# A change to a kernel

A Trainium2 kernel in raw Bass. Each change is traced through the code before it is run; then its result is given, and at the end why.

## The inputs

From the reference program:

~~~python
kernel_name = 'mk_macaron_d2_jaxref_r4_87f14c'
~~~

The reference program's inputs, by name, type and shape:

~~~text
L0_attn_x: float32 [4, 1024, 256]
L0_attn_W_qkv: float32 [768, 256]
L0_attn_W_o: float32 [256, 256]
L0_ffn_W_router: float32 [256, 4]
L0_ffn_W1: float32 [4, 256, 1024]
L0_ffn_b1: float32 [4, 1024]
L0_ffn_Wo: float32 [1024, 256]
L0_ffn_bo: float32 [256]
L0_ffn_ln_gamma: float32 [256]
L0_ffn_ln_beta: float32 [256]
L1_attn_Wqkv: float32 [256, 768]
L1_attn_bqkv: float32 [768]
L1_attn_gamma_q: float32 [256]
L1_attn_beta_q: float32 [256]
L1_attn_gamma_k: float32 [256]
L1_attn_beta_k: float32 [256]
L1_attn_Wo: float32 [256, 256]
L1_attn_bo: float32 [256]
L1_ffn_w_gate: float32 [704, 256]
L1_ffn_w_up: float32 [704, 256]
L1_ffn_w_down: float32 [256, 704]
~~~

## The kernel

This version passes the check below. Parts that the changes do not touch are left out, as marked.

~~~python
from contextlib import ExitStack
import concourse.bass as bass
from concourse import mybir
F32 = mybir.dt.float32
BF16 = mybir.dt.bfloat16
I32 = mybir.dt.int32
U32 = mybir.dt.uint32
ALU = mybir.AluOpType
ACT = mybir.ActivationFunctionType
AX = mybir.AxisListType
P = 128
BATCH, SEQ, D = 4, 1024, 256
TOKENS = BATCH * SEQ
TILES = TOKENS // P
BT = SEQ // P
KD = D // P
HEADS, HD = 16, 16
HG = 4
GROUPS = HEADS // HG
ITS = BATCH * GROUPS
EXPERTS, INNER = 4, 1024
KI = INNER // P
SLOTS = TILES + EXPERTS - 1
FI = 704
KF = -(-FI // P)
BLOCK = 16
LN_EPS = 1e-5
# ... lines 28 to 30 left out
SROWS = HD * len(QROWS)
def pipeline(eng, n, stages, unroll=2, loop=True):
    deepest = max(stage[0] for stage in stages)
    head = -(-(deepest + 2) // unroll) * unroll
    tail = n - n % unroll
    def step(s, static, phase):
        for k, stage, *every in stages:
            p = (phase - k) % unroll
            if (not static or 0 <= s - k < n) and (not every or p % every[0] == 0):
                stage(s - k, p)
    for s in range(min(head, n + deepest)):
        step(s, True, s % unroll)
    if not loop:
        tail = head
    elif tail > head:
        with eng.Fori(head, tail - unroll + 1, unroll) as s:
            for u in range(unroll):
                step(s + u if u else s, False, u)
    for s in range(max(tail, head), n + deepest):
        step(s, True, s % unroll)
def reuse(eng, sem, t, per=1, back=2):
    if not isinstance(t, int) or t >= back:
        eng.wait_ge(sem, (t - back + 1) * per)
class Chain:
    def __init__(self, eng, sem, per, pause=None, tiles=1):
        self.eng, self.sem, self.per, self.pause, self.tiles = eng, sem, per, pause, tiles
    def at(self, t):
        self.base, self.n = t * self.per, 0
        return self
    def done(self, ins):
        self.n += 1
        assert self.n <= self.per * self.tiles
        ins.then_inc(self.sem, 1)
    def link(self, ins):
        self.done(ins)
        self.eng.wait_ge(self.sem, self.base + self.n)
    def end(self):
        assert self.n == self.per * self.tiles, self.n
# ... lines 69 to 71 left out
def take_moments(dve, c, x, stats, moments, eps):
    dve.memset(c.pause, 0.0)
    c.link(dve.bn_stats(stats, x))
    dve.memset(c.pause, 0.0)
    c.link(dve.bn_aggr(moments, stats))
    c.done(dve.tensor_scalar(moments[:, 1:2], moments[:, 1:2], eps, None, ALU.add))
# ... lines 78 to 88 left out
def setup_phase(nc, st, sem):
    made, zeroed = sem("setup_made"), sem("setup_zeroed")
    loaded, filled = st.weights_loaded, st.slots_filled
    with nc.Block() as block:
        @block.sync
        def _(sp):
            x = st.x_in.rearrange("(t p) d -> p t d", p=P)
            for q in range(4):
                sp.dma_start(st.X[:, q * 8:q * 8 + 8, :], x[:, q * 8:q * 8 + 8, :]).then_inc(st.x_loaded[q], 16)
            sp.dma_start(st.w_router[:], st.router_in.rearrange("(k p) e -> p k e", p=P)).then_inc(loaded, 16)
            for row, src in ((st.bo_moe, st.bo_in), (st.gamma, st.gamma_in), (st.beta, st.beta_in)):
                sp.dma_start(row[:], src.partition_broadcast(P)).then_inc(loaded, 16)
            for w, src in ((st.wo_attn, st.wo_attn_in),):
                sp.dma_start(w[:], src.rearrange("(g p) d -> p g d", p=P)).then_inc(loaded, 16)
            sp.dma_start(st.w_qkv[:], st.qkv_in.rearrange("(k p) d -> p k d", p=P)).then_inc(loaded, 16)
# ... lines 104 to 111 stand in the diff
            pool.memset(st.ident_bf[:], 0.0).then_inc(made, 1)
            pool.memset(st.ones[:], 1.0).then_inc(made, 1)
            pool.memset(st.upper[:], 1.0).then_inc(made, 1)
            pool.memset(st.hide_k_after_q[:], 0.0).then_inc(made, 1)
            pool.memset(st.hide_q_before_k[:], 0.0).then_inc(made, 1)
            pool.memset(st.pick_sum[:], 0.0).then_inc(made, 1)
# ... lines 118 to 134 left out
            pool.iota(st.iota_i[:], pattern=[[1, SLOTS]], base=0, channel_multiplier=0).then_inc(made, 1)
# ... lines 136 to 139 left out
        def _(dve):
            dve.memset(st.zeros[:], 0.0).then_inc(zeroed, 1)
def route_phase(nc, st, sem, tag, after_attention):
    normed, turned, evacuated = sem(tag + "normed"), sem(tag + "turned"), sem(tag + "evacuated")
    moment, rooted = sem(tag + "moment"), sem(tag + "rooted")
# ... lines 145 to 147 left out
    counted, sorting, placed, scattered = (sem(tag + n) for n in ("counted", "sorting", "placed", "scattered"))
    x_ready, halved = sem(tag + "x_ready"), sem(tag + "halved")
    MOMENTS = 4 if after_attention else 3
    with ExitStack() as ctx:
        sb = lambda n, s, d=F32: ctx.enter_context(nc.sbuf_tensor(tag + n, s, d))
        ps = lambda n, s, d=F32: ctx.enter_context(nc.psum_tensor(tag + n, s, d))
        xn = [sb(f"xn{i}", [P, D]) for i in (0, 1)]
        stats = [sb(f"stats{i}", [P, 6]) for i in (0, 1)]
        moments = [sb(f"moments{i}", [P, 2]) for i in (0, 1)]
        rstd = [sb(f"rstd{i}", [P, 1]) for i in (0, 1)]
        xnT = [sb(f"xnT{i}", [P, KD, P]) for i in (0, 1)]
# ... lines 159 to 167 left out
        filled = sb("filled", [P, EXPERTS, TILES])
# ... lines 169 to 178 left out
        fp4 = fp4_weights(nc, st, sem, ctx, psA) if after_attention else None
        block = ctx.enter_context(nc.Block())
        @block.sync
        def _(sp):
            if after_attention:
                with sp.Fori(0, BATCH) as b:
                    with sp.Fori(0, BT - 1, 2) as pair:
                        for p in (0, 1):
                            sp.wait_ge(ot_used, b * BT + pair + p + 1)
                            src = st.attn_t[b, :, :, bass.ds((pair + p) * P, P)]
                            sp.dma_start(ot[p][:], src.rearrange("g p q -> p g q")).then_inc(ot_in[p], 16)
# ... lines 190 to 196 left out
        def _(dve):
            chain = Chain(dve, moment, MOMENTS, st.pause[:])
            def measure(t, p):
                c = chain.at(t)
                reuse(dve, rooted, t)
                if not after_attention:
                    dve.wait_ge(x_ready, t + 1)
                else:
                    dve.wait_ge(projected, t + 1)
                    c.link(dve.tensor_tensor(st.X[:, t, :], psA[p][:, 0:D], st.X[:, t, :], ALU.add))
                take_moments(dve, c, st.X[:, t, :], stats[p][:], moments[p][:], LN_EPS)
                c.end()
            def norm(t, p):
                dve.wait_ge(rooted, t + 1)
                reuse(dve, turned, t)
                reuse(dve, kept, t)
                normalize(dve, xn[p][:], st.X[:, t, :], moments[p][:], rstd[p][:]).then_inc(normed, 1)
# ... lines 214 to 220 stand in the diff
            s.link(dve.tensor_tensor(hit[:].rearrange("p e t -> p t e"), logits[:],
                                     best[:].unsqueeze(2).broadcast_to([P, TILES, EXPERTS]), ALU.is_ge))
            s.done(dve.tensor_copy(onehot[:, 0, :], hit[:, 0, :]))
            s.link(dve.tensor_scalar(left[:], hit[:, 0, :], -1.0, 1.0, ALU.mult, ALU.add))
            for e in range(1, EXPERTS):
# ... lines 226 to 230 left out
            s.done(dve.tensor_copy(rank[:].rearrange("p e t -> p (e t)"), psN[:, 0:ET]))
            s.link(dve.tensor_copy(total[:].rearrange("p e t -> p (e t)"), psN[:, ET:2 * ET]))
            for e in range(EXPERTS):
                s.done(dve.tensor_tensor_scan(running[:, e, :], st.ones[:, 0:TILES], total[:, e, :], 0.0,
                                              ALU.mult, ALU.add))
# ... lines 236 to 245 left out
            for e in range(EXPERTS):
                base = rank[:, e, :]
                ins = dve.scalar_tensor_tensor(out=filled[:, e, :], in0=first[:, e:e + 1].broadcast_to([P, TILES]),
# ... lines 249 to 269 left out
        def _(act):
            def evacuate(t, p):
                act.wait_ge(turned, t + 1)
                reuse(act, logit, t)
                act.activation(xnT[p][:].rearrange("p k q -> p (k q)"), psT[p][:, 0:D],
                               ACT.Copy).then_inc(evacuated, 1)
            pipeline(act, TILES, [(0, evacuate)])
            if after_attention:
                fp4.scalar(act)
        @block.gpsimd
        def _(pool):
            def root(t, p):
                pool.wait_ge(moment, MOMENTS * (t + 1))
                reuse(pool, normed, t)
                pool.tensor_tensor(rstd[p][:], moments[p][:, 1:2], st.minus_half[:], ALU.pow).then_inc(rooted, 1)
            def keep(t, p):
                pool.wait_ge(normed, t + 1)
                pool.tensor_copy(XN[:, t, :], xn[p][:]).then_inc(kept, 1)
# ... lines 288 to 294 stand in the diff
            pool.wait_ge(scattered, 16 * TILES)
        @block.tensor
        def _(pe):
            def project(t, p):
                pe.wait_ge(ot_in[p], 8 * (t - p) + 16)
                reuse(pe, moment, t, MOMENTS)
                for g in range(GROUPS):
                    mm = pe.matmul(psA[p][:, 0:D], ot[p][:, g, :], st.wo_attn[:, g, :],
                                   start=g == 0, stop=g == GROUPS - 1)
                mm.then_inc(projected, 1)
                pe.wait_ge(projected, t + 1)
                pe.sem_inc(ot_used, 1)
            def turn(t, p):
                pe.wait_ge(normed, t + 1)
                reuse(pe, evacuated, t)
# ... lines 310 to 312 left out
            def router(t, p):
                pe.wait_ge(evacuated, t + 1)
                reuse(pe, logit_out, t)
                for k in range(KD):
                    mm = pe.matmul(psL[p][:, 0:EXPERTS], xnT[p][:, k, :], st.w_router[:, k, :],
                                   start=k == 0, stop=k == KD - 1)
                mm.then_inc(logit, 1)
            if after_attention:
# ... lines 321 to 328 stand in the diff
            pe.matmul(psN[:, ET:2 * ET], st.ones[:], oh, start=True, stop=True).then_inc(counted, 1)
            if after_attention:
                fp4.tensor(pe)
def expert_phase(nc, st, sem, tag):
    names = ("turned evacuated up biased gelu gturned gevac down out rooted normed scaled").split()
    turned, evacuated, up, biased, gelu, gturned, gevac, down, out, rooted, normed, scaled = (sem(tag + n) for n in names)
    x_in = [sem(tag + f"x_in{i}") for i in (0, 1)]
    r_in = [sem(tag + f"r_in{i}") for i in (0, 1)]
    stored = [sem(tag + f"stored{i}") for i in (0, 1)]
    w_in = sem(tag + "w_in")
    OUT, SCALE = 5, 2
    with ExitStack() as ctx:
        sb = lambda n, s, d=F32: ctx.enter_context(nc.sbuf_tensor(tag + n, s, d))
        ps = lambda n, s, d=F32: ctx.enter_context(nc.psum_tensor(tag + n, s, d))
# ... lines 343 to 351 left out
        stats = [sb(f"stats{i}", [P, 6]) for i in (0, 1)]
        moments = [sb(f"moments{i}", [P, 2]) for i in (0, 1)]
# ... lines 354 to 360 left out
        def _(sp):
            sp.dma_start(w1[:], st.w1_in.rearrange("(k p) i -> p k i", p=P)).then_inc(w_in, 16)
            def load(t, p):
                reuse(sp, turned, t)
                sp.dma_start(xs[p][:], st.sorted_x[bass.ds(t * P, P), :]).then_inc(x_in[p], 16)
            def load_residual(t, p):
                reuse(sp, out, t, OUT)
                sp.dma_start(xr[p][:], st.sorted_x[bass.ds(t * P, P), :]).then_inc(r_in[p], 16)
            def store(t, p):
                sp.wait_ge(scaled, SCALE * (t + 1))
                sp.dma_start(st.sorted_y[bass.ds(t * P, P), :], yo[p][:]).then_inc(stored[p], 16)
            pipeline(sp, SLOTS, [(0, load), (2, load_residual), (5, store)])
            sp.wait_ge(stored[0], 16 * ((SLOTS + 1) // 2))
            sp.wait_ge(stored[1], 16 * (SLOTS // 2))
        @block.tensor
        def _(pe):
            pe.wait_ge(w_in, 16)
            def turn(t, p):
# ... lines 379 to 383 left out
            def up_proj(t, p):
                pe.wait_ge(evacuated, t + 1)
# ... lines 386 to 407 left out
        def _(act):
            def evacuate(t, p):
                act.wait_ge(turned, t + 1)
                reuse(act, up, t)
                act.activation(xsT[p][:].rearrange("p k q -> p (k q)"), psT[p][:, 0:D],
                               ACT.Copy).then_inc(evacuated, 1)
            def activate(t, p):
                act.wait_ge(biased, t + 1)
                reuse(act, gturned, t)
                act.activation(g[p][:], hb[p][:], ACT.Gelu).then_inc(gelu, 1)
            def evacuate_gelu(t, p):
                act.wait_ge(gturned, t + 1)
                reuse(act, down, t)
                act.activation(gT[p][:].rearrange("p k q -> p (k q)"), psG[:], ACT.Copy).then_inc(gevac, 1)
            pipeline(act, SLOTS, [(0, evacuate), (1, activate), (2, evacuate_gelu)])
        @block.vector
        def _(dve):
            chain = Chain(dve, out, OUT, st.pause[:])
            def bias(t, p):
# ... lines 427 to 429 left out
                dve.tensor_tensor(hb[p][:], psH[:], st.b1[:, bass.ds(e * INNER, INNER)], ALU.add).then_inc(biased, 1)
# ... lines 431 to 440 left out
            def norm(t, p):
                dve.wait_ge(rooted, t + 1)
                normalize(dve, y[p][:], y[p][:], moments[p][:], rstd[p][:]).then_inc(normed, 1)
            pipeline(dve, SLOTS, [(1, bias), (3, finish), (4, norm)])
        @block.gpsimd
        def _(pool):
            chain = Chain(pool, scaled, SCALE)
            def root(t, p):
                pool.wait_ge(out, OUT * (t + 1))
                reuse(pool, normed, t)
                pool.tensor_tensor(rstd[p][:], moments[p][:, 1:2], st.minus_half[:], ALU.pow).then_inc(rooted, 1)
            def scale(t, p):
                c = chain.at(t)
                pool.wait_ge(normed, t + 1)
                if not isinstance(t, int) or t >= 2:
                    pool.wait_ge(stored[p], 8 * (t - p))
                c.link(pool.tensor_tensor(yo[p][:], y[p][:], st.gamma[:], ALU.mult))
                c.done(pool.tensor_tensor(yo[p][:], yo[p][:], st.beta[:], ALU.add))
                c.end()
            pipeline(pool, SLOTS, [(0, root), (1, scale)])
class Gather:
    def __init__(self, st, sem, tag, group):
        self.st, self.group, self.arrived = st, group, sem(tag + "arrived")
        self.landed = [sem(tag + f"landed{i}") for i in (0, 1)]
    def start(self, pool, g):
        for t in range(g * self.group, (g + 1) * self.group):
            pool.indirect_dma_start(self.st.gathered[:, t, :], None, self.st.sorted_y[:, :],
                                    bass.IndirectOffsetOnAxis(ap=self.st.slot[:, t:t + 1], axis=0)
                                    ).then_inc(self.landed[g % 2], 16)
    def relay(self, pool, g):
        pool.wait_ge(self.landed[g % 2], 16 * self.group * (g // 2 + 1))
        pool.sem_inc(self.arrived, self.group)
# ... lines 473 to 511 stand in the diff
                reuse(dve, turned, g, G)
                for j in range(G):
                    normalize(dve, xn[p][:, j, :], st.X[:, g * G + j, :], moments[p][:, j, :],
                              rstd[p][:, j:j + 1]).then_inc(normed, 1)
            def take_rest(g, p):
                for c in range(CH):
# ... lines 518 to 545 stand in the diff
                for c in range(CH):
                    sp.wait_ge(cut, g * CH + c + 1)
                    side, half = c // KD, c % KD
# ... lines 549 to 558 stand in the diff
                for j in range(G):
                    pe.wait_ge(normed, g * G + j + 1)
                    if not isinstance(g, int) or g > 0 or j >= 2:
                        pe.wait_ge(evacuated, g * G + j - 1)
                    for k in range(KD):
                        mm = pe.transpose(psT[j % 2][:, k * P:(k + 1) * P], xn[p][:, j, k * P:(k + 1) * P],
                                          st.ident[:])
                    mm.then_inc(turned, 1)
# ... lines 567 to 583 stand in the diff
        @block.scalar
        def _(act):
            def evacuate(g, p):
                reuse(act, v_ready, g, G)
                for j in range(G):
                    act.wait_ge(turned, g * G + j + 1)
# ... lines 590 to 608 stand in the diff
    (scored, reduced, maxed, max_turned, max_out, paired, raised, expd, weighted, o_out, summed, sums_out, inverted,
     scaled, v_set, padded) = (sem(tag + n) for n in names)
    stacked = [sem(tag + f"stacked{i}") for i in (0, 1)]
    max_in = [sem(tag + f"max_in{i}") for i in (0, 1)]
    stored = [sem(tag + f"stored{i}") for i in (0, 1)]
    PARTS = len(QROWS)
# ... lines 615 to 620 left out
    MAX = 4
    with ExitStack() as ctx:
        sb = lambda n, s, d=F32: ctx.enter_context(nc.sbuf_tensor(tag + n, s, d))
        ps = lambda n, s, d=F32: ctx.enter_context(nc.psum_tensor(tag + n, s, d))
# ... lines 625 to 634 left out
        on = [sb(f"on{i}", [P, SEQ]) for i in (0, 1)]
        psS = [ps(f"psS{i}", [P, 512]) for i in (0, 1)]
        psE = [ps(f"psE{i}", [P, SEQ]) for i in (0, 1)]
        psO = ps("psO", [P, SEQ])
# ... lines 639 to 669 left out
        def _(sp):
            def load(it, p):
                for side, stack, rows in ((0, sq, QROWS), (1, sk, KROWS)):
                    for r, part in enumerate(rows):
                        src = st.qk_parts[part, side, bass.ds(it, 1), :, :].rearrange("o (h d) t -> d (o h) t", d=HD)
                        sp.dma_start(stack[p][r * HD:(r + 1) * HD, :, :], src).then_inc(stacked[p], 16)
            def store(it, p):
                sp.wait_ge(scaled, it + 1)
                sp.dma_start(st.attn_t.rearrange("b g p q -> (b g) p q")[bass.ds(it, 1), :, :]
                             .rearrange("o p q -> (o p) q"), on[p][:]).then_inc(stored[p], 16)
            def pair(it, p):
                sp.wait_ge(reduced, (it + 1) * RING)
                n = HG * BT
                for a in (0, 1):
                    dst = sq[p][SROWS + a:SROWS + a + 1, :, :].rearrange("o h (t q) -> o (h t) q", q=P)
                    sp.dma_start(dst, maxT[p][a * n:(a + 1) * n, :]).then_inc(max_in[p], 16)
# ... lines 686 to 700 left out
        def _(pool):
# ... lines 702 to 707 left out
            def set_v(it, p):
                if not isinstance(it, int) or it >= 2:
                    pool.wait_ge(weighted, BT * (it - 1))
                pool.tensor_copy(va[p][:, :, :, 0:HD], st.V[:, it, :, :].rearrange("p k (h d) -> p k h d", d=HD)
                                 ).then_inc(v_set, 1)
            def scale(it, p):
                pool.wait_ge(inverted, INVERT * (it + 1))
                if not isinstance(it, int) or it >= 2:
                    pool.wait_ge(stored[p], 8 * (it - p))
# ... lines 717 to 725 left out
        def _(pe):
# ... lines 727 to 759 left out
            def weigh(it, p, kt, qt):
                if qt == kt:
                    pe.wait_ge(expd, it * BT * HG + HG * (kt + 1))
                    if kt == 0:
                        pe.wait_ge(v_set, 4 + it + 1)
                        if not opening(it):
                            pe.wait_ge(sums_out, it)
                cols = slice(qt * P, (qt + 1) * P)
                for h in range(HG):
                    mm = pe.matmul(psO[32 * h:32 * h + 32, cols], va[p][:, kt, h, :],
                                   PT[(kt * HG + h) % (2 * HG)][:, cols], start=kt == 0 and qt % HG == 0,
                                   stop=kt == qt, skip_group_check=True)
                if qt == BT - 1:
                    mm.then_inc(weighted, 1)
# ... lines 774 to 798 left out
        def _(dve):
            chain = Chain(dve, maxed, MAX)
# ... lines 801 to 847 left out
        def _(act):
            def exps(it, p, kt, heads=range(HG)):
                for h in heads:
                    v = kt * HG + h
                    act.wait_ge(raised, it * BT * HG + v + 1)
                    if h == 0 and (not opening(it) or kt >= 2):
                        act.wait_ge(weighted, it * BT + kt - 1)
                    act.activation(PT[v % (2 * HG)][:, kt * P:], psE[v % 2][:, kt * P:], ACT.Exp,
                                   scale=float(HD) ** -0.5).then_inc(expd, 1)
            def take_out(it, p):
                act.wait_ge(weighted, BT * (it + 1))
                if not opening(it):
                    act.wait_ge(scaled, it)
                act.activation(ou[:], psO[:], ACT.Copy).then_inc(o_out, 1)
            def take_sums(it, p):
# ... lines 863 to 865 left out
                act.activation(sums[:], psO[:], ACT.Copy).then_inc(sums_out, 1)
# ... lines 867 to 882 left out
    c.link(dve.tensor_reduce(scale, x, AX.X, ALU.max, apply_absolute_value=True))
# ... lines 884 to 888 left out
    c.link(dve.scalar_tensor_tensor(out=v, in0=v, scalar=1.0 - 2.0 ** -24, in1=m, op0=ALU.mult, op1=ALU.add))
    return wide(scale)
def fp4_weights(nc, st, sem, ctx, ps):
    loaded, quant, turned, out = (sem("fw_" + n) for n in ("loaded", "quant", "turned", "out"))
    sb = lambda n, s, d=F32: ctx.enter_context(nc.sbuf_tensor("fw_" + n, s, d))
# ... lines 894 to 900 left out
    whole, rest = FI // P, FI % P
# ... lines 902 to 904 left out
        for w, src in ((raw[0], st.w_gate_in), (raw[1], st.w_up_in)):
# ... lines 906 to 908 left out
        for row, src in ((st.lin_bias[:], st.lin_b_in), (st.lin_gamma[:, 0:D], st.lin_gq_in),
                         (st.lin_gamma[:, D:], st.lin_gk_in), (st.lin_beta[:, 0:D], st.lin_bq_in),
                         (st.lin_beta[:, D:], st.lin_bk_in), (st.lin_bo[:], st.lin_bo_in)):
# ... lines 912 to 938 left out
    def scalar(act):
        for n, (i, r, k) in enumerate(pieces):
            act.wait_ge(turned, n + 1)
            if i < 2:
                width = min(P, FI - r * P)
                dst = (st.w_gate, st.w_up)[i][:, k, r * P:r * P + width]
            else:
                width, dst = P, st.w_down[:, k, r * P:(r + 1) * P]
            act.activation(dst, ps[n % 2][:, 0:width], ACT.Copy).then_inc(out, 1)
    parts = Store()
    parts.sync, parts.vector, parts.tensor, parts.scalar = sync, vector, tensor, scalar
    return parts
def fp4_ffn_phase(nc, st, sem, tag, gathers):
# ... lines 952 to 955 left out
    MOMENTS, NORMQ, XD, SIL, HQ, HD2 = 3, 4, 1, 2, 7, 2
    XB, HB = D // BLOCK, FI // BLOCK
    gather, joined = (Gather(st, sem, tag, 2), sem(tag + "joined")) if gathers else (None, None)
    with ExitStack() as ctx:
        sb = lambda n, s, d=F32: ctx.enter_context(nc.sbuf_tensor(tag + n, s, d))
        ps = lambda n, s, d=F32: ctx.enter_context(nc.psum_tensor(tag + n, s, d))
        stats = [sb(f"stats{i}", [P, 2, 6]) for i in (0, 1)]
        moments = [sb(f"moments{i}", [P, 2, 2]) for i in (0, 1)]
# ... lines 964 to 988 left out
        def _(dve):
# ... lines 990 to 994 left out
            def measure(t, p):
                c, i = moment_chain.at(t), p // 2
                reuse(dve, rooted, t, back=4)
                if gathers:
                    dve.wait_ge(gather.arrived, t + 2)
                    pair = st.X[:, bass.ds(t, 2), :]
# ... lines 1001 to 1018 left out
            def add(t, p):
# ... lines 1020 to 1024 left out
        def _(pool):
            x_chain = Chain(pool, xdone, XD, tiles=2)
            h_chain = Chain(pool, hdone, HD2)
            def root(t, p):
# ... lines 1029 to 1060 left out
        def _(act):
            silu_chain = Chain(act, silu, SIL)
            def evacuate(t, p):
# ... lines 1064 to 1073 left out
            def evacuate_h(t, p):
                act.wait_ge(hturned, t + 1)
                reuse(act, down, t)
                act.activation(hqT[p % 2][:].rearrange("p k q -> p (k q)"), psH[:, 0:KF * P], ACT.Copy).then_inc(hevac, 1)
            pipeline(act, TILES, [(5, gate), (7, evacuate_h), (4, evacuate)], unroll=4)
        @block.tensor
        def _(pe):
            pe.wait_ge(padded, 2)
            def turn(t, p):
# ... lines 1083 to 1087 left out
            def gate_up(t, p):
                pe.wait_ge(evacuated, t + 1)
# ... lines 1090 to 1108 left out
def linear_attention_phase(nc, st, sem, tag):
# ... lines 1110 to 1114 left out
    MOMENTS, BIAS, SCALED, AFFINE, KEVAC, MASKED, STATED, DIVIDED, ADDED = 3, 7, 4, 2, 3, 4, 2, 3, 1
    VW = HD + 1
    CW = HEADS // KD * VW
    ROWG = 4
    with ExitStack() as ctx:
        sb = lambda n, s, d=F32: ctx.enter_context(nc.sbuf_tensor(tag + n, s, d))
        ps = lambda n, s, d=F32: ctx.enter_context(nc.psum_tensor(tag + n, s, d))
        two = lambda n, s, d=F32: [sb(f"{n}{i}", s, d) for i in (0, 1)]
        stats, moments, rstd = two("stats", [P, 2, 6]), two("moments", [P, 2, 2]), two("rstd", [P, 2])
        xn, xnT = two("xn", [P, 2, D]), two("xnT", [P, KD, P])
# ... lines 1125 to 1129 left out
        at = two("at", [P, ROWG, 512])
# ... lines 1131 to 1138 left out
        psT, psQ, psW, psO = (ps(n, [P, 512]) for n in ("psT", "psQ", "psW", "psO"))
# ... lines 1140 to 1143 left out
        def _(pool):
# ... lines 1145 to 1155 left out
            for b in range(HEADS // KD):
# ... lines 1157 to 1165 left out
                for c in range(KD):
                    pool.tensor_copy(bdmask[:, c * CW + b * VW:c * CW + b * VW + HD], a).then_inc(preset, 1)
# ... lines 1168 to 1172 left out
                pool.tensor_tensor(e, e, a[:, 0:1], ALU.add).then_inc(preset, 1)
# ... lines 1174 to 1180 left out
            def root(t, p):
                pool.wait_ge(moment, MOMENTS * (t + 2))
# ... lines 1183 to 1186 left out
            def shift(t, p):
                pool.wait_ge(normed, t - p % 2 + 2)
                pool.tensor_tensor(st.X[:, t, :], st.X[:, t, :], st.lin_bo[:], ALU.add).then_inc(shifted, 1)
            def root_qk(t, p):
                pool.wait_ge(biased, BIAS * (t + 1))
# ... lines 1192 to 1203 left out
        def _(dve):
# ... lines 1205 to 1209 left out
            def measure(t, p):
# ... lines 1211 to 1214 left out
            def norm(t, p):
# ... lines 1216 to 1239 left out
            def bias_qkv(t, p):
                c = bias_chain.at(t)
                dve.wait_ge(qkv, t + 1)
# ... lines 1243 to 1250 left out
                for a in (0, 1):
                    ins = dve.bn_stats(stats2[p % 2][:, a, :], qk[p % 2][:, a, :])
                    (c.link if a else c.done)(ins)
                dve.memset(st.pause[:], 0.0)
                for a in (0, 1):
                    ins = dve.bn_aggr(moments2[p % 2][:, a, :], stats2[p % 2][:, a, :])
# ... lines 1257 to 1259 left out
            def divide(t, p):
                c = divide_chain.at(t)
                dve.wait_ge(weighted, t + 1)
# ... lines 1263 to 1274 left out
            def advance(t, p):
                c = state_chain.at(t)
                c.n = 1
                dve.wait_ge(weighted, t + 1)
                dve.wait_ge(stated, STATED * t + 1)
# ... lines 1280 to 1282 left out
            def add(t, p):
                dve.wait_ge(out, t + 1)
                dve.wait_ge(shifted, t + 1)
                dve.tensor_tensor(st.X[:, t, :], psW[:, 0:D], st.X[:, t, :], ALU.add).then_inc(added, 1)
# ... lines 1287 to 1289 left out
        def _(act):
            kevac_chain = Chain(act, kevac, KEVAC)
            act.wait_ge(preset, 1000)
            def evacuate(t, p):
                act.wait_ge(turned, t + 1)
                reuse(act, qkv, t)
                act.activation(xnT[p % 2][:].rearrange("p k q -> p (k q)"), psT[:, 0:D], ACT.Copy).then_inc(evacuated, 1)
# ... lines 1297 to 1309 left out
            def evacuate_y(t, p):
                act.wait_ge(yturned, t + 1)
                reuse(act, out, t)
                act.activation(yT[p % 2][:].rearrange("p k q -> p (k q)"), psT[:, 0:D], ACT.Copy).then_inc(yevac, 1)
            pipeline(act, TILES, [(6, evacuate_ker), (3, evacuate), (8, evacuate_y), (5, square)], unroll=4)
        @block.tensor
        def _(pe):
            pe.wait_ge(preset, 1000)
            def turn(t, p):
                pe.wait_ge(normed, t + 1)
                reuse(pe, kevac, t, KEVAC, back=3)
                if isinstance(t, int) and 1 <= t < 3:
                    pe.wait_ge(evacuated, t)
# ... lines 1323 to 1325 left out
            def pair(t, p):
                pe.wait_ge(kevac, KEVAC * (t + 1))
                reuse(pe, masked, t, MASKED, back=1)
                for c in range(KD):
                    for rg in range(ROWG):
                        rows = slice(32 * rg, 32 * rg + 32)
# ... lines 1332 to 1364 stand in the diff
                    pe.wait_ge(biased, BIAS * (t + 2) + 2)
                for c in range(KD):
                    mm = pe.matmul(psW[:, c * CW:(c + 1) * CW], ker[p % 2][:, 1, c * P:(c + 1) * P],
                                   vv[p][:, c * (HEADS // KD):(c + 1) * (HEADS // KD), :].rearrange("p h w -> p (h w)"),
                                   start=c == 0, stop=True, skip_group_check=True)
                mm.then_inc(update, 1)
            def out_proj(t, p):
                pe.wait_ge(yevac, t + 1)
                pe.wait_ge(biased, BIAS * (min(t + 5, TILES - 1) if isinstance(t, int) else t + 5) + 2)
                if isinstance(t, int) and t + 5 >= TILES:
                    pe.wait_ge(stated, STATED * min(t + 2, TILES - 1) + 1)
                if isinstance(t, int) and t + 3 >= TILES:
                    pe.wait_ge(added, ADDED * t)
                for k in range(KD):
                    mm = pe.matmul(psW[:, 0:D], yT[p % 2][:, k, :], st.lin_wo[:, k, :], start=k == 0, stop=k == KD - 1)
                mm.then_inc(out, 1)
            def turn_y(t, p):
                pe.wait_ge(divided, DIVIDED * (t + 1))
                pe.wait_ge(evacuated, min(t + 6, TILES) if isinstance(t, int) else t + 6)
                if isinstance(t, int) and t + 5 >= TILES:
                    pe.wait_ge(kevac, KEVAC * min(t + 3, TILES))
                if isinstance(t, int) and t + 2 >= TILES:
# ... lines 1387 to 1390 left out
            def turn_ker(t, p):
                pe.wait_ge(squared, t + 1)
                pe.wait_ge(evacuated, min(t + 3, TILES) if isinstance(t, int) else t + 3)
                reuse(pe, yevac, t, back=3)
                for a in (0, 1):
                    for k in range(KD):
# ... lines 1397 to 1404 stand in the diff
    st.router_in = ins["router_in"]
    st.w1_in = ins["w1_in"]
    st.b1_in = ins["b1_in"]
    st.wo_moe_in = ins["wo_moe_in"]
    st.bo_in = ins["bo_in"]
    st.gamma_in = ins["gamma_in"]
    st.beta_in = ins["beta_in"]
    st.qkv_in = ins["qkv_in"]
    st.wo_attn_in = ins["wo_attn_in"]
    st.w_gate_in = ins["w_gate_in"]
    st.w_up_in = ins["w_up_in"]
    st.w_down_in = ins["w_down_in"]
    st.lin_qkv_in = ins["lin_qkv_in"]
    st.lin_b_in = ins["lin_b_in"]
    st.lin_gq_in = ins["lin_gq_in"]
    st.lin_bq_in = ins["lin_bq_in"]
    st.lin_gk_in = ins["lin_gk_in"]
    st.lin_bk_in = ins["lin_bk_in"]
    st.lin_wo_in = ins["lin_wo_in"]
    st.lin_bo_in = ins["lin_bo_in"]
    def run(phase, *args):
        own = []
        def sem(name):
            own.append(nc.alloc_semaphore(name))
            return own[-1]
# ... lines 1430 to 1432 left out
    st.sorted_x = nc.dram_tensor("sorted_x", [SLOTS * P, D], F32, kind="Internal").ap()
    st.sorted_y = nc.dram_tensor("sorted_y", [SLOTS * P, D], F32, kind="Internal").ap()
    st.qk_parts = nc.dram_tensor("qk_parts", [3, 2, ITS, HG * HD, SEQ], BF16, kind="Internal").ap()
    st.attn_t = nc.dram_tensor("attn_t", [BATCH, GROUPS, P, SEQ], F32, kind="Internal").ap()
    with ExitStack() as ctx:
        def sb(name, shape, dt=F32):
            return ctx.enter_context(nc.sbuf_tensor(name, shape, dt))
        st.X = sb("X", [P, TILES, D])
        st.ident = sb("ident", [P, P])
        st.ident_bf = sb("ident_bf", [P, P], BF16)
        st.ones = sb("ones", [P, P])
        st.upper = sb("upper", [P, P])
        st.hide_k_after_q = sb("hide_k_after_q", [P, P], BF16)
        st.hide_q_before_k = sb("hide_q_before_k", [P, P], BF16)
        st.pick_sum = sb("pick_sum", [P, P])
        st.zeros = sb("zeros", [P, D])
        st.minus_half = sb("minus_half", [P, 1])
        st.half = sb("half", [P, 1])
        st.pause = sb("pause", [P, 1])
        st.w_router = sb("w_router", [P, KD, EXPERTS])
        st.slot = sb("slot", [P, TILES], U32)
        st.expert_of = sb("expert_of", [P, SLOTS], I32)
        st.iota_i = sb("iota_i", [P, SLOTS], I32)
        st.iota_f = sb("iota_f", [P, SLOTS])
        st.weights_loaded = nc.alloc_semaphore("weights_loaded")
        st.slots_filled = nc.alloc_semaphore("slots_filled")
        st.x_loaded = [nc.alloc_semaphore(f"x_loaded{q}") for q in range(4)]
        st.bo_moe = sb("bo_moe", [P, D])
        st.gamma = sb("gamma", [P, D])
        st.beta = sb("beta", [P, D])
        st.w_qkv = sb("w_qkv", [P, KD, 3 * D])
        st.wo_attn = sb("wo_attn", [P, GROUPS, D])
        st.wo_moe = sb("wo_moe", [P, KI, D])
        st.b1 = sb("b1", [P, EXPERTS * INNER])
        run(setup_phase)
        with nc.sbuf_tensor("V", [P, ITS, BT, HG * HD], F32) as st.V:
            with nc.sbuf_tensor("gathered", [P, TILES, D], F32) as st.gathered:
# ... lines 1470 to 1473 left out
        st.w_gate = sb("w_gate", [P, KD, FI])
        st.w_up = sb("w_up", [P, KD, FI])
        st.w_down = sb("w_down", [P, KF, D])
        st.lin_w = sb("lin_w", [P, KD, 3 * D])
        st.lin_wo = sb("lin_wo", [P, KD, D])
        st.lin_bias = sb("lin_bias", [P, 3 * D])
        st.lin_gamma = sb("lin_gamma", [P, 2 * D])
        st.lin_beta = sb("lin_beta", [P, 2 * D])
        st.lin_bo = sb("lin_bo", [P, D])
# ... lines 1483 to 1489 left out
def finish_phase(nc, st, sem, out):
    written = sem("written")
    with nc.Block() as block:
        @block.sync
        def _(sp):
            y = out.rearrange("(t p) d -> p t d", p=P)
            for q in range(4):
                sp.dma_start(y[:, q * 8:q * 8 + 8, :], st.X[:, q * 8:q * 8 + 8, :]).then_inc(written, 16)
            sp.wait_ge(written, 16 * 4)
def kernel(**inputs):
# ... lines 1500 to 1531 left out
    ins = {k: nc.dram_tensor(k, v.shape, _mybir.dt.from_np(v.dtype), kind="ExternalInput").ap()
# ... lines 1533 to 1537 left out
~~~

## The check

Each version is built for the chip and then run in the instruction-level simulator with its race detector on. The run must end, and the outputs must be finite and agree with the reference within bounds. A version can fail by a data race, a semaphore race, a deadlock, NaN or inf, wrong values, a read of memory that it has not written, or a refusal by the build. The simulator fills memory that was never written with NaN and refuses most reads of bytes that still belong to an earlier tile.

## Change 1, to the kernel above

~~~diff
--- before.py
+++ after.py
@@ -104,8 +104,8 @@
             sp.dma_start(st.wo_moe[:], st.wo_moe_in.rearrange("(k p) d -> p k d", p=P)).then_inc(loaded, 16)
             sp.dma_start(st.b1[:], st.b1_in.partition_broadcast(P)).then_inc(loaded, 16)
             sp.wait_ge(zeroed, 1)
-            for j in range(SLOTS):
-                sp.dma_start(st.sorted_x[j * P:(j + 1) * P, :], st.zeros[:]).then_inc(filled, 16)
+            sp.dma_start(st.sorted_x.rearrange("(j p) d -> p j d", p=P),
+                         st.zeros[:].unsqueeze(1).broadcast_to([P, SLOTS, D])).then_inc(filled, 16)
         @block.gpsimd
         def _(pool):
             pool.memset(st.ident[:], 0.0).then_inc(made, 1)
@@ -214,7 +214,7 @@
             def take_logits(t, p):
                 dve.wait_ge(logit, t + 1)
                 dve.tensor_copy(logits[:, t, :], psL[p][:, 0:EXPERTS]).then_inc(logit_out, 1)
-            pipeline(dve, TILES, [(0, measure), (1, norm), (4, take_logits)])
+            pipeline(dve, TILES, [(0, measure), (1, norm), (5, take_logits)])
             s = Chain(dve, sorting, 29).at(0)
             dve.wait_ge(logit_out, TILES)
             s.link(dve.tensor_reduce(best[:], logits[:], AX.X, ALU.max))
@@ -288,7 +288,7 @@
             pipeline(pool, TILES, [(0, root), (1, keep)])
             pool.wait_ge(kept, TILES)
             pool.wait_ge(placed, 6)
-            pool.wait_ge(st.slots_filled, 16 * SLOTS)
+            pool.wait_ge(st.slots_filled, 16)
             for t in range(TILES):
                 pool.indirect_dma_start(st.sorted_x[:, :], bass.IndirectOffsetOnAxis(ap=st.slot[:, t:t + 1], axis=0),
                                         XN[:, t, :], None).then_inc(scattered, 16)
@@ -321,8 +321,10 @@
                 pe.sem_inc(ot_used, 2)
             else:
                 pe.wait_ge(st.weights_loaded, 16 * WEIGHT_LOADS)
-            pipeline(pe, TILES, ([(0, project)] if after_attention else []) +
-                     [(1, turn), (2, router)] if after_attention else [(0, turn), (1, router)])
+            if after_attention:
+                pipeline(pe, TILES, [(0, project), (3, router), (2, turn)])
+            else:
+                pipeline(pe, TILES, [(1, router), (0, turn)])
             pe.wait_ge(sorting, 9)
             oh = onehot[:].rearrange("p e t -> p (e t)")
             pe.matmul(psN[:, 0:ET], st.upper[:], oh, start=True, stop=True)
@@ -473,39 +475,46 @@
 def qkv_phase(nc, st, sem, tag):
     names = "moment rooted normed turned evacuated qk high rest cut v v_out".split()
     moment, rooted, normed, turned, evacuated, qk, high, rest, cut, v_ready, v_out = (sem(tag + n) for n in names)
-    stored = [sem(tag + f"stored{i}") for i in (0, 1)]
     G = 4
     NG = TILES // G
     CH = 2 * D // P
+    stored = [sem(tag + f"stored{c}") for c in range(CH)]
     MOMENTS = 4
     gather = Gather(st, sem, tag, G)
     with ExitStack() as ctx:
         sb = lambda n, s, d=F32: ctx.enter_context(nc.sbuf_tensor(tag + n, s, d))
         ps = lambda n, s, d=F32: ctx.enter_context(nc.psum_tensor(tag + n, s, d))
-        stats = [sb(f"stats{i}", [P, 6]) for i in (0, 1)]
+        stats = [sb(f"stats{i}", [P, G, 6]) for i in (0, 1)]
         moments = [sb(f"moments{i}", [P, G, 2]) for i in (0, 1)]
         rstd = [sb(f"rstd{i}", [P, G]) for i in (0, 1)]
         xn = [sb(f"xn{i}", [P, G, D]) for i in (0, 1)]
         xnT = [sb(f"xnT{i}", [P, KD, G * P]) for i in (0, 1)]
-        hi = [sb(f"hi{i}", [P, G * P], BF16) for i in (0, 1)]
-        mid = [sb(f"mid{i}", [P, G * P], BF16) for i in (0, 1)]
-        low = [sb(f"low{i}", [P, G * P], BF16) for i in (0, 1)]
+        hi = [sb(f"hi{i}", [P, G * P], BF16) for i in range(CH)]
+        mid = [sb(f"mid{i}", [P, G * P], BF16) for i in range(CH)]
+        low = [sb(f"low{i}", [P, G * P], BF16) for i in range(CH)]
         remainder = [sb(f"remainder{i}", [P, G * P]) for i in (0, 1)]
         psT = [ps(f"psT{i}", [P, 512]) for i in (0, 1)]
-        psQ = [ps(f"psQ{i}", [P, 512]) for i in (0, 1)]
+        psQ = [ps(f"psQ{i}", [P, 512]) for i in range(CH)]
         psV = [ps(f"psV{i}", [P, 512]) for i in (0, 1)]
         block = ctx.enter_context(nc.Block())
         @block.vector
         def _(dve):
-            chain = Chain(dve, moment, MOMENTS * G, st.pause[:])
+            chain = Chain(dve, moment, MOMENTS, st.pause[:])
             def measure(g, p):
                 c = chain.at(g)
                 dve.wait_ge(gather.arrived, (g + 1) * G)
                 reuse(dve, normed, g, G)
+                tiles = st.X[:, bass.ds(g * G, G), :]
+                c.link(dve.tensor_tensor(tiles, st.gathered[:, bass.ds(g * G, G), :], tiles, ALU.add))
+                dve.memset(c.pause, 0.0)
                 for j in range(G):
-                    t = g * G + j
-                    c.link(dve.tensor_tensor(st.X[:, t, :], st.gathered[:, t, :], st.X[:, t, :], ALU.add))
-                    take_moments(dve, c, st.X[:, t, :], stats[j % 2][:], moments[p][:, j, :], LN_EPS)
+                    ins = dve.bn_stats(stats[p][:, j, :], st.X[:, g * G + j, :])
+                c.link(ins)
+                dve.memset(c.pause, 0.0)
+                for j in range(G):
+                    ins = dve.bn_aggr(moments[p][:, j, :], stats[p][:, j, :])
+                c.link(ins)
+                c.done(dve.tensor_scalar(moments[p][:, :, 1], moments[p][:, :, 1], LN_EPS, None, ALU.add))
                 c.end()
             def norm(g, p):
                 dve.wait_ge(rooted, g + 1)
@@ -518,28 +527,29 @@
                     dve.wait_ge(high, g * CH + c + 1)
                     if not isinstance(g, int) or g > 0 or c >= 2:
                         dve.wait_ge(cut, g * CH + c - 1)
-                        dve.wait_ge(stored[c % 2], 24 * (g * CH + c - c % 2))
-                    dve.tensor_tensor(remainder[c % 2][:], psQ[c % 2][:], hi[c % 2][:],
+                    if not isinstance(g, int) or g > 0:
+                        dve.wait_ge(stored[c], 48 * g)
+                    dve.tensor_tensor(remainder[c % 2][:], psQ[c][:], hi[c][:],
                                       ALU.subtract).then_inc(rest, 1)
                     dve.wait_ge(rest, 2 * (g * CH + c) + 1)
-                    dve.tensor_copy(mid[c % 2][:], remainder[c % 2][:]).then_inc(rest, 1)
-            pipeline(dve, NG, [(0, measure), (1, norm), (2, take_rest)])
+                    dve.tensor_copy(mid[c][:], remainder[c % 2][:]).then_inc(rest, 1)
+            pipeline(dve, NG, [(0, measure), (1, norm), (3, take_rest)])
         @block.gpsimd
         def _(pool):
             def root(g, p):
-                pool.wait_ge(moment, MOMENTS * G * (g + 1))
+                pool.wait_ge(moment, MOMENTS * (g + 1))
                 reuse(pool, normed, g, G)
                 pool.tensor_tensor(rstd[p][:], moments[p][:, :, 1], st.minus_half[:].broadcast_to([P, G]),
                                    ALU.pow).then_inc(rooted, 1)
             def parts(g, p):
                 for c in range(CH):
                     pool.wait_ge(rest, 2 * (g * CH + c + 1))
-                    if not isinstance(g, int) or g > 0 or c >= 2:
-                        pool.wait_ge(stored[c % 2], 24 * (g * CH + c - c % 2))
-                    pool.tensor_tensor(low[c % 2][:], remainder[c % 2][:], mid[c % 2][:],
+                    if not isinstance(g, int) or g > 0:
+                        pool.wait_ge(stored[c], 48 * g)
+                    pool.tensor_tensor(low[c][:], remainder[c % 2][:], mid[c][:],
                                        ALU.subtract).then_inc(cut, 1)
             pipeline(pool, NG, [(0, lambda g, p: gather.start(pool, g)), (1, lambda g, p: gather.relay(pool, g)),
-                                (2, root), (4, parts)], loop=False)
+                                (2, root), (5, parts)], loop=False)
         @block.sync
         def _(sp):
             def store(g, p):
@@ -549,10 +559,10 @@
                     for part, src in enumerate((hi, mid, low)):
                         dst = st.qk_parts[part, side, bass.ds((g - p) * 2 + 2 * half, 2), :,
                                           p * G * P:(p + 1) * G * P]
-                        sp.dma_start(dst.rearrange("a r t -> (a r) t"), src[c % 2][:]).then_inc(stored[c % 2], 16)
+                        sp.dma_start(dst.rearrange("a r t -> (a r) t"), src[c % 2][:]).then_inc(stored[c], 16)
             pipeline(sp, NG, [(0, store)])
             for s in stored:
-                sp.wait_ge(s, 48 * NG * CH // 2)
+                sp.wait_ge(s, 48 * NG)
         @block.tensor
         def _(pe):
             def turn(g, p):
@@ -567,17 +577,16 @@
             def project(g, p):
                 pe.wait_ge(evacuated, (g + 1) * G)
                 for c in range(CH):
-                    if not isinstance(g, int) or g > 0 or c >= 2:
-                        pe.wait_ge(rest, 2 * (g * CH + c - 2) + 1)
+                    if not isinstance(g, int) or g > 0:
+                        pe.wait_ge(rest, 2 * ((g - 1) * CH + c) + 1)
                     for k in range(KD):
-                        mm = pe.matmul(psQ[c % 2][:], st.w_qkv[:, k, c * P:(c + 1) * P], xnT[p][:, k, :],
+                        mm = pe.matmul(psQ[c][:], st.w_qkv[:, k, c * P:(c + 1) * P], xnT[p][:, k, :],
                                        start=k == 0, stop=k == KD - 1)
                     mm.then_inc(qk, 1)
-                for j in range(G):
-                    if not isinstance(g, int) or g > 0 or j >= 2:
-                        pe.wait_ge(v_out, g * G + j - 1)
+                    if not isinstance(g, int) or g > 0 or c >= 2:
+                        pe.wait_ge(v_out, g * G + c - 1)
                     for k in range(KD):
-                        mm = pe.matmul(psV[j % 2][:, 0:D], xnT[p][:, k, j * P:(j + 1) * P],
+                        mm = pe.matmul(psV[c % 2][:, 0:D], xnT[p][:, k, c * P:(c + 1) * P],
                                        st.w_qkv[:, k, 2 * D:3 * D], start=k == 0, stop=k == KD - 1)
                     mm.then_inc(v_ready, 1)
             pipeline(pe, NG, [(0, turn), (1, project)])
@@ -590,19 +599,17 @@
                     act.activation(xnT[p][:, :, j * P:(j + 1) * P],
                                    psT[j % 2][:, 0:D].rearrange("p (k q) -> p k q", k=KD),
                                    ACT.Copy).then_inc(evacuated, 1)
-            def take_high(g, p):
+            def take(g, p):
                 for c in range(CH):
                     act.wait_ge(qk, g * CH + c + 1)
-                    if not isinstance(g, int) or g > 0 or c >= 2:
-                        act.wait_ge(stored[c % 2], 24 * (g * CH + c - c % 2))
-                    act.activation(hi[c % 2][:], psQ[c % 2][:], ACT.Copy).then_inc(high, 1)
-            def take_v(g, p):
-                for j in range(G):
-                    act.wait_ge(v_ready, g * G + j + 1)
-                    act.activation(st.V[:, bass.ds((g - p) * 2, GROUPS), p * G + j, :],
-                                   psV[j % 2][:, 0:D].rearrange("p (g f) -> p g f", g=GROUPS),
+                    if not isinstance(g, int) or g > 0:
+                        act.wait_ge(stored[c], 48 * g)
+                    act.activation(hi[c][:], psQ[c][:], ACT.Copy).then_inc(high, 1)
+                    act.wait_ge(v_ready, g * G + c + 1)
+                    act.activation(st.V[:, bass.ds((g - p) * 2, GROUPS), p * G + c, :],
+                                   psV[c % 2][:, 0:D].rearrange("p (g f) -> p g f", g=GROUPS),
                                    ACT.Copy).then_inc(v_out, 1)
-            pipeline(act, NG, [(0, evacuate), (1, take_high), (1, take_v)])
+            pipeline(act, NG, [(0, evacuate), (1, take)])
 def attention_phase(nc, st, sem, tag):
     names = ("scored reduced maxed max_turned max_out paired raised expd weighted o_out summed sums_out inverted "
              "scaled v_set padded").split()
@@ -1332,33 +1339,44 @@
                         mm = pe.matmul(psA[rg][:, c * 2 * P:(c + 1) * 2 * P], kerT[p % 2][rows, 1, c, :],
                                        halfq[p % 2][rows, c, :, :].rearrange("p e q -> p (e q)"), start=True, stop=True)
                 mm.then_inc(pairs, 1)
-            def project(t, p):
-                pe.wait_ge(evacuated, t + 1)
-                if not isinstance(t, int) or t >= 1:
-                    pe.wait_ge(biased, BIAS * (t - 1) + 1)
-                if not isinstance(t, int) or t >= 3:
-                    pe.wait_ge(stated, STATED * (t - 3) + 1)
-                elif t >= 1:
-                    pe.wait_ge(biased, BIAS * (t - 1) + 2)
-                for k in range(KD):
+            def project_qk(k):
+                def stage(t, p):
+                    if k == 0:
+                        pe.wait_ge(evacuated, t + 1)
+                        if not isinstance(t, int) or t >= 1:
+                            pe.wait_ge(biased, BIAS * (t - 1) + 1)
                     pe.matmul(psQ[:], xnT[p % 2][:, k, :], st.lin_w[:, k, 0:2 * D], start=k == 0, stop=k == KD - 1)
-                for k in range(KD):
-                    mm = pe.matmul(psW[:, 0:D], xnT[p % 2][:, k, :], st.lin_w[:, k, 2 * D:], start=k == 0, stop=k == KD - 1)
-                mm.then_inc(qkv, 1)
-            def weigh(t, p):
-                pe.wait_ge(masked, MASKED * (t + 1))
+                return stage
+            def project_v(k):
+                def stage(t, p):
+                    if k == 0:
+                        if not isinstance(t, int) or t >= 3:
+                            pe.wait_ge(stated, STATED * (t - 3) + 1)
+                        elif t >= 1:
+                            pe.wait_ge(biased, BIAS * (t - 1) + 2)
+                    mm = pe.matmul(psW[:, 0:D], xnT[p % 2][:, k, :], st.lin_w[:, k, 2 * D:], start=k == 0,
+                                   stop=k == KD - 1)
+                    if k == KD - 1:
+                        mm.then_inc(qkv, 1)
+                return stage
+            def weigh_state(t, p):
                 reuse(pe, divided, t, DIVIDED, back=1)
                 reuse(pe, stated, t, STATED, back=1)
                 for c in range(KD):
                     pe.matmul(psO[:, c * CW:(c + 1) * CW], kerT[p % 2][:, 0, c, :], state[:, c * CW:(c + 1) * CW],
                               start=c == 0, stop=False, skip_group_check=True)
-                for rg in range(ROWG):
+            def weigh(rg):
+                def stage(t, p):
+                    pe.wait_ge(masked, MASKED * t + rg + 1)
                     for c in range(KD):
                         for e in (0, 1):
                             h = head_at(rg, c, e)
-                            mm = pe.matmul(psO[:, h * VW:(h + 1) * VW], at[p % 2][:, rg, (2 * c + e) * P:(2 * c + e + 1) * P],
+                            mm = pe.matmul(psO[:, h * VW:(h + 1) * VW],
+                                           at[p % 2][:, rg, (2 * c + e) * P:(2 * c + e + 1) * P],
                                            vv[p][:, h, :], start=False, stop=True, skip_group_check=True)
-                mm.then_inc(weighted, 1)
+                    if rg == ROWG - 1:
+                        mm.then_inc(weighted, 1)
+                return stage
             def updates(t, p):
                 reuse(pe, added, t, ADDED, back=3)
                 if isinstance(t, int) and t < 3:
@@ -1397,8 +1415,10 @@
                         mm = pe.transpose(psT[:, (a * KD + k) * P:(a * KD + k + 1) * P],
                                           ker[p % 2][:, a, k * P:(k + 1) * P], st.ident[:])
                 mm.then_inc(kturned, 1)
-            pipeline(pe, TILES, [(6, turn_ker), (7, updates), (7, pair), (3, turn), (4, project), (8, turn_y),
-                                 (7, weigh), (9, out_proj)], unroll=4)
+            pipeline(pe, TILES, [(6, turn_ker), (7, updates), (7, pair), (3, turn), (7, weigh_state),
+                                 (4, project_qk(0)), (8, turn_y), (7, weigh(0)), (4, project_qk(1)), (7, weigh(1)),
+                                 (4, project_v(0)), (7, weigh(2)), (4, project_v(1)), (7, weigh(3)),
+                                 (9, out_proj)], unroll=4)
 def build(nc, ins, out):
     st = Store()
     st.x_in = ins["x_in"]
~~~

### Trace

1. The hunks in order.
 - Setup: the SLOTS zero-fill DMAs of `sorted_x` become one broadcast DMA on `filled`.
 - Route: `take_logits` moves to stage 5, the wait on `slots_filled` becomes 16, and PE's stage lists are reordered.
 - qkv: `stored` becomes four semaphores, hi/mid/low and psQ become four buffers, `stats` gets a G axis, and MOMENTS counts per group.
 - qkv engines: `take_rest` and `parts` get new indices and stages. The SP store gets `stored[c]` and a new final wait. `project` and `take` interleave Q and V.
 - Linear attention: `project` and `weigh` split into sub-stages.

2. Setup fill. SLOTS = 32+4-1 = 35. Destination `(j p) d -> p j d` is [128, 35, 256], and the source is [128, 35 with step 0, 256]. A repeated source is legal by the Trainium skill's DMA page, and each destination element is named once. The fill is about 35 runs of 1 KiB per partition, far below 65,535 descriptors per engine. One DMA gives 16, and `pool.wait_ge(st.slots_filled, 16)` needs that full 16. Closed.

3. Route schedule: does the router placed before turn block? After attention, PE step s is project(s), router(s-3), turn(s-2).
 - project(5) needs measure(3).
 - router(2) needs evacuated 3, fed by turn(2) at PE step 4, and logit_out 1, from take_logits(0) at DVE step 5.
 - DVE step 5 first does measure(5), which needs project(5), issued before router(2) in PE step 5. It then does norm(4), which reuses turned 3, from turn(2). No cycle.
 - Without attention, router(4) at PE step 5 needs logit_out 3, from take_logits(2) at DVE step 7. norm(6) before it needs turned 5, that is turn(4) at PE step 4. No cycle at the last trips either, since static steps clip both sides alike. `x_ready`'s producer is left out and unchanged.

4. qkv counts and space. PSUM is psT 2 + psQ 4 + psV 2 = 8 banks, exactly the eight available. The SBUF growth is six [P,512] BF16 buffers, 6 KiB, plus a small `stats` growth. No limit total can be formed from the printed lines. In `measure`, link(add), link(last bn_stats), link(last bn_aggr) and done give 4 = MOMENTS. Root waits 4(g+1), which matches. Only the last of four bn_stats carries an increment, but VectorE's queue is strict FIFO and bn_aggr waits on that last increment. `moments[p]` reuse is covered through normed, which follows rooted.

5. qkv deadlock test. Pool step s does start(s), relay(s-1), root(s-2), parts(s-5). DVE step s does measure(s), norm(s-1), take_rest(s-3).
 - take_rest(0), c=2, waits cut 1, from parts(0) at Pool step 5. Ahead of that stands root(3), which needs moment 16, from measure(3) at the start of DVE step 3. This is available.
 - Middle trip: take_rest(3) at DVE step 6 needs parts(3) at Pool step 8, behind root(6), fed by measure(6) in DVE step 6. Available.
 - PE project(1), c=0, waits rest 1 and v_out 3. ACT's take(0) delivers v_out in c order, and take_rest(0) delivers rest. Last trip g=7: rest 2·24+1 = 49 comes from take_rest(6). No cycle.

6. Buffer identity across engines. The writers are:
 - ACT: `act.activation(hi[c][:], psQ[c][:], ACT.Copy)`.
 - DVE: `dve.tensor_copy(mid[c][:], remainder[c % 2][:])`.
 - Pool: `pool.tensor_tensor(low[c][:], ...)`.

 The reader is `sp.dma_start(dst.rearrange("a r t -> (a r) t"), src[c % 2][:]).then_inc(stored[c], 16)`. The question is whether SP reads the buffer that was written. With CH = 4:
 - c=0 reads index 0.
 - c=1 reads index 1.
 - c=2 reads index 0.
 - c=3 reads index 1.

 Indices 2 and 3 are written, but no store reads them. With KD = 2, `side = c // KD` is 1 for c=2, so the K-side parts receive the Q-side columns.

7. Is the extra read of `hi[0]` ordered with its next write? In g=0, store c=0 reads hi[0] after cut 1 and adds 48 in all to stored[0]. Store c=2 reads hi[0] after cut 3 and adds to stored[2]. In g=1, ACT's c=0 write waits `qk` 5 and `stored[c]`, 48·1, with c=0, which is stored[0] ≥ 48. Only the first reader feeds that count.

8. Could another wait order them indirectly?
 - `qk` 5 comes from project(1) c=0, which waits evacuated 8 and rest 1.
 - Rest 1 precedes even cut 1.
 - ACT's earlier waits in evacuate(2), on turned and v_ready, follow norms, and no norm waits on any stored.
 - ACT's take(0) has no stored wait.

 Nothing before ACT's write waits stored[2]. The c=2 DMA may be unissued or in flight when ACT overwrites hi[0], so nothing orders the two. Being later on SP's queue does not help: the Trainium skill's DMA page orders only through the full completion semaphore, and stored[0] says nothing of a later DMA.

9. The same holds for mid[0]: DVE in g=1 waits cut 3 and stored[0] 48, and cut 3 only permits the c=2 store to be issued. low[0] in Pool waits rest 10 and stored[0] 48, again not stored[2]. Index 1 with c=3 repeats the pattern against stored[3]. No read finds unwritten bytes, since cut 3 implies indices 0 and 1 were written.

10. SP's final waits: each stored[c] gets 3·16·8 = 384 = 48·NG. They end the phase but do not order the writes inside it.

11. Linear attention, which comes after qkv. `weigh_state` loses the masked wait. PE's `pair` in the same step already waits kevac for kerT, and psO is still guarded by `divided`. psQ, psW and psO groups interleave in separate tensors. `weigh(rg)` waits masked 4t+rg+1; the masked producer lines are left out, so the per-rg order is not settled here.

12. Weighing. The stale `src[c % 2]` gives two faults: K columns replaced by Q columns on every schedule, visible only at the comparison, and an unordered read/write on hi[0] from g=1 onward. The second is a missing order on every schedule, and the race detector meets it during qkv, before outputs are compared. The forecast is a data race, with wrong values as the fallback.

Verdict before the run: it fails with a data race (chance of passing: 2 in 100).

### Result

The version failed with a data race.

~~~text
RaceCondition: Single-core race (core 0)
WRITE(q_hi0) without proper synchronization with prior op READ(q_hi0) that updates q_stored2 to 16, but this WRITE only waited on q_stored2 >= 0 since its last clear or decrement (301 increments before that are not counted). The prior op is SDMA packets on HWDGE queue of SP (qSPDynamicHW) engines 0,1,2,3,4,5,6,7,8,9,10,11,12,13,14,15 (#125 on engine 0).
Prior Instruction I-2642 :  SP DMACopy wait:S[q_cut]>=3 out=[dt.bfloat16@qk_parts_set+1048576:[[1024, 128], [1, 512]]] in=[dt.bfloat16@q_hi0_set:[[512, 128], [1, 512]]] queue=qSPDynamicHW mode=Copy oob_is_err=True cce_op=AluOpType.bypass single_packet=False ant_dge_precooked=True  update:S[q_stored2]+=16
Current Instruction I-3202 : ACT Activation wait:S[q_stored0]>=48 out=[dt.bfloat16@q_hi0_set:[[512, 128], [1, 512]]] in=[dt.float32@q_psQ0_set:[[512, 128], [1, 512]], 0, 1, 0] func=ActivationFunctionType.Copy  update:S[q_high]++1
~~~

## Trying a fix

Step 6 found the slip and steps 7 and 8 the missing order. The message's WRITE is ACT's `hi[0]` write after `stored[0]` 48, its READ the c=2 store at `cut` 3 that adds to `stored[2]`, named q_stored2. The store has to read `src[c]`, for all three parts.

~~~diff
--- before.py
+++ after.py
@@ -560,5 +560,5 @@
                         dst = st.qk_parts[part, side, bass.ds((g - p) * 2 + 2 * half, 2), :,
                                           p * G * P:(p + 1) * G * P]
-                        sp.dma_start(dst.rearrange("a r t -> (a r) t"), src[c % 2][:]).then_inc(stored[c], 16)
+                        sp.dma_start(dst.rearrange("a r t -> (a r) t"), src[c][:]).then_inc(stored[c], 16)
             pipeline(sp, NG, [(0, store)])
             for s in stored:
~~~

With `src[c]`, `stored[c]` counts exactly the three reads of `hi[c]`, `mid[c]` and `low[c]`, so each writer's wait for 48·g covers all earlier reads, and the K side gets its own columns. Counts, space and the final 48·NG stay as they were. The risk is a fault hidden behind this one, most likely in the linear attention, where the interleaved stages and the order of `masked` rest on lines left out. Chance of passing: 82 in 100.

The patched version passed the check.

The run confirms that `src[c]` removes the race, and that no second fault hid behind it in the simulator; the patched version was not run on a chip. The patch cures the fault: each store reads the buffer its semaphore guards, and nothing of the change is given up. The other hunks passed together with it, so the split of `weigh` over `masked` passed, but no run tested it alone.

## Why change 1 failed

The rule comes from the code: a writer's wait protects a buffer only if every earlier read of that buffer is ordered before the write. For the c=2 store's read of `hi[0]` that takes either a wait that counts that read's own completion or another wait that orders it. The c=2 store's read of `hi[0]` had neither. The Trainium skill's DMA page agrees that only the full completion increment shows a transfer has ended.

Before the change, buffers, `stored[c % 2]` and its counts all went by parity, so group 1, c=0 waited for 24·4 = 96, both chunks' stores. A chip would be harmed: by the code, K-side parts get Q-side data whatever the timing (not run), and the overwrite can reach a store in flight.

The trace in hindsight. Step 6 decided it, by setting `src[c % 2][:]` against the writers' index c. Steps 7 and 8 carried it to the pair that the message names.

The second fault in step 6, wrong columns in the K-side parts, follows from the code but was not run to a comparison. The patched version does not have it.

Step 11 left the per-rg order of `masked` open because its producer lines are not printed. The patched version keeps that split, so the simulator run met no fault there; the same holds for the single fill and the new stage orders. Step 3 notes that the producer of `x_ready` is left out; the change does not touch it.

To carry over. When a change gives each chunk its own buffer and its own completion semaphore, check every reader's index as well as the writers': a store that keeps the old modulo reads one buffer and signals for another.
